# A change to a kernel

A Trainium2 kernel in Tile. Each change is traced through the code before it is run; then its result is given, and at the end why.

## The inputs

From the reference program:

~~~python
kernel_name = 'mk_seq_preln_d2_jaxref_r4_c1d18b'
~~~

The reference program's inputs, by name, type and shape:

~~~text
L0_attn_x: float32 [4, 1024, 256]
L0_attn_w_attn: float32 [256, 768]
L0_attn_b_attn: float32 [768]
L0_attn_w_proj: float32 [256, 256]
L0_attn_b_proj: float32 [256]
L0_ffn_router_w: float32 [256, 4]
L0_ffn_router_b: float32 [4]
L0_ffn_wq: float32 [4, 256, 256]
L0_ffn_bq: float32 [4, 256]
L0_ffn_wk: float32 [4, 256, 256]
L0_ffn_bk: float32 [4, 256]
L0_ffn_wv: float32 [4, 256, 256]
L0_ffn_bv: float32 [4, 256]
L0_ffn_wo: float32 [4, 256, 256]
L0_ffn_bo: float32 [4, 256]
L1_attn_Wq: float32 [256, 256]
L1_attn_Wk: float32 [256, 256]
L1_attn_Wv: float32 [256, 256]
L1_attn_Wo: float32 [256, 256]
L1_ffn_gate_w: float32 [256, 64]
L1_ffn_shared_gate_w: float32 [256, 1]
L1_ffn_shared_gate_up_w: float32 [256, 1024]
L1_ffn_shared_down_w: float32 [512, 256]
L1_ffn_expert_gate_up_w: float32 [64, 256, 256]
L1_ffn_expert_down_w: float32 [64, 128, 256]
~~~

## The kernel

This version passes the check below. Parts that the changes do not touch are left out, as marked.

~~~python
from contextlib import ExitStack
import numpy as np
import concourse.bass as bass
import concourse.tile as tile
from concourse import mybir
from concourse.masks import make_identity
from concourse._compat import with_exitstack
F32 = mybir.dt.float32
BF16 = mybir.dt.bfloat16
U32 = mybir.dt.uint32
I32 = mybir.dt.int32
AF = mybir.ActivationFunctionType
ALU = mybir.AluOpType
AX = mybir.AxisListType
PSUM = bass.MemoryType.PSUM
DRAM = bass.MemoryType.DRAM
P = 128
B, T, C = 4, 1024, 256
H, HD = 16, 16
VW = HD + 1
NG = 4
NT = T // P
NTOK = B * T
E0 = 4
E1, TOPK, CAP = 64, 8, 128
I1, IS = 128, 512
EPS = 1e-5
NEG = -1.0e12
# ... lines 29 to 44 stand in the diff
        nc = self.nc
        self.const = ctx.enter_context(tc.tile_pool(name="const", bufs=1))
# ... lines 47 to 52 stand in the diff
            t = self.xpool.tile([P, NT, C], F32, tag=f"x{b}", name=f"x{b}")
            queue = nc.scalar if b else nc.sync
            queue.dma_start(out=t, in_=ins["x"][b].rearrange("(i p) c -> p i c", p=P))
            self.x.append(t)
        self.ident = self.const.tile([P, P], F32, tag="ident", name="ident")
# ... lines 58 to 72 stand in the diff
            nc.vector.bn_stats(st, x[:, i, :])
            nc.vector.bn_aggr(mv[:, i, :], st)
        rstd = self.small.tile([P, NT], F32, tag="rstd", name="rstd")
        nc.vector.tensor_scalar(rstd, mv[:, :, 1], EPS, None, ALU.add)
        nc.scalar.activation(rstd, rstd, AF.Sqrt)
        nc.vector.reciprocal(rstd, rstd)
        shift = self.small.tile([P, NT], F32, tag="shift", name="shift")
        nc.vector.scalar_tensor_tensor(shift, mv[:, :, 0], -1.0, rstd, ALU.mult, ALU.mult)
        for i in range(NT):
            nc.gpsimd.tensor_scalar(
                rows[:, i, 0:C], x[:, i, :], rstd[:, i : i + 1], shift[:, i : i + 1],
                ALU.mult, ALU.add,
            )
        yield
        yield
        yield
        xnT = (pool or self.npool).tile([P, 2, T], F32, tag="xnT", name="xnT")
        for h in range(2):
            pt = ps.tile([P, 2, 4, P], F32, tag="s", name="pt")
            for q in range(4):
                for c in range(2):
                    nc.tensor.transpose(
                        pt[:, c, q, :], rows[:, 4 * h + q, c * P : (c + 1) * P], self.ident
                    )
            nc.scalar.copy(
                xnT[:, :, h * 512 : (h + 1) * 512], pt.rearrange("p c q t -> p c (q t)")
            )
            if h == 0:
                yield
        self.xnT_of[b] = xnT
    def open_attention(self, ctx):
        tc, nc = self.tc, self.nc
        self.ps = ctx.enter_context(tc.tile_pool(name="ps", bufs=2, space=PSUM))
        self.ps_m = ctx.enter_context(tc.tile_pool(name="ps_m", bufs=3, space=PSUM))
        self.ps_av = ctx.enter_context(tc.tile_pool(name="ps_av", bufs=1, space=PSUM))
        self.qk = ctx.enter_context(tc.tile_pool(name="qk", bufs=3))
        self.pp = ctx.enter_context(tc.tile_pool(name="pp", bufs=6))
        self.p2 = ctx.enter_context(tc.tile_pool(name="p2", bufs=2))
        held = ctx.enter_context(tc.tile_pool(name="held", bufs=1))
# ... lines 112 to 137 left out
    def project(self, w, g, xnT, name, n=NT):
        nc = self.nc
        pt = self.ps.tile([P, 2, 512], F32, tag="s", name=name)
# ... lines 141 to 151 left out
    def project_v(self, w, xnT, v, n=NT):
# ... lines 153 to 192 left out
        first = n if n <= 4 else (n + 1) // 2
        halves = [(0, first * P)] + ([(first * P, (n - first) * P)] if n > first else [])
# ... lines 195 to 211 left out
        q, half, _ = step
# ... lines 213 to 221 left out
        width = o["nq"] * P - self.exp_from(o, kt, causal)
# ... lines 223 to 229 left out
        masks, after = [], []
# ... lines 231 to 298 left out
        pm = self.ps_m.tile([P, 512], F32, tag="t", name="pm")
# ... lines 300 to 308 left out
        first = kt == u["kts"][0]
# ... lines 310 to 335 left out
        pt = self.ps_m.tile([P, 4, 4, 32], F32, tag="t", name="py")
# ... lines 337 to 351 left out
    def project_out(self, y, wo, give, n=NT):
# ... lines 353 to 375 left out
        def give(i, m, po):
            xs = self.x[b][:, i : i + m, :]
            self.nc.vector.tensor_tensor(xs, po, xs, ALU.add)
        return give
    def run_attention(self, jobs, causal):
        with self.tc.manual_schedule(engines={mybir.EngineType.PE}):
            self._run_attention(jobs, causal)
    def _run_attention(self, jobs, causal):
        units = [u for job in jobs for u in self.units_of(job, causal)]
        ahead, behind, starts = [], [], {}
# ... lines 386 to 395 left out
        def begin(name, u, parts, now=False):
# ... lines 397 to 400 left out
        def settle(parts):
            for _ in parts:
                pass
            if parts in running:
                running.remove(parts)
# ... lines 406 to 416 left out
                u["job"]["y"] = self.p2.tile([P, NT, C], F32, tag="y", name="y", bufs=1)
            yield from parts
        def make_qk(u):
            yield from u["job"]["make_qk"](u["job"], u["g"])
        def values(u):
            yield from u["job"]["values"](u["job"])
        def finish(u):
            for o in units:
# ... lines 425 to 433 stand in the diff
                continue
            if u["g"] == 0:
                at = max(u["first"] - 24, before)
                before = u["first"]
                starts.setdefault(at, []).append(("prepare", u, prepare))
            at = max(0, u["first"] - 6)
            if held[2:]:
                at = max(at, min(u["first"], held[-3] + lead))
# ... lines 442 to 444 left out
        for tick in range(len(ahead) + lead + 4):
# ... lines 446 to 464 left out
            while late and late[0][0] <= tick:
# ... lines 466 to 469 left out
                if kt == u["kts"][-1] and half == 1:
# ... lines 471 to 474 left out
                    if u["g"] == NG - 1 and u["last"]:
                        begin("finish", u, finish(u))
                        ended.append(u["finish"])
            if b is not None and len(b[0]["es"][b[1][0]]) == 2:
                late += [(tick + 2 + h, b[0], b[1][0], h) for h in range(2)]
            for _ in range((len(running) + 3) // 4):
# ... lines 481 to 489 stand in the diff
        return t
    def load_row(self, pool, name, src):
# ... lines 492 to 494 left out
    def layer0_attn(self):
        tc, nc, ins = self.tc, self.nc, self.ins
        wp, rp = self.w1, self.r1
# ... lines 498 to 507 left out
        kc = self.p2.tile([P, T], F32, tag="kc", name="kc")
        nc.sync.dma_start(out=kc, in_=ins["pos_rows"])
        self.ffn_constants()
        jobs = []
        for b in range(B):
# ... lines 513 to 533 left out
            def finish(job, b=b):
                yield from self.project_out(job["y"], wo, self.add_to_x(b))
                yield from self.route0(b)
            jobs.append(dict(n=NT, prepare=prepare, make_qk=make_qk, values=values, finish=finish))
        self.run_attention(jobs, causal=True)
# ... lines 539 to 550 stand in the diff
        nc.sync.dma_start(out=self.rw, in_=ins["r_w"].rearrange("(c p) e -> p c e", p=P))
        self.rb = rp.tile([P, E0], F32, tag="rb", name="rb")
        nc.sync.dma_start(out=self.rb, in_=ins["r_b"].to_broadcast([P, E0]))
        self.tie = rp.tile([P, E0, E0], F32, tag="tie", name="tie")
        nc.gpsimd.memset(self.tie, 1.0)
        nc.gpsimd.affine_select(
            self.tie, self.tie, pattern=[[1, E0], [-1, E0]], compare_op=ALU.is_gt, fill=0.0, base=0,
            channel_multiplier=0,
        )
        self.f_bq = rp.tile([P, E0, NG], F32, tag="bq", name="bq")
        self.f_bk = rp.tile([P, E0, NG], F32, tag="bk", name="bk")
        nc.sync.dma_start(out=self.f_bq, in_=ins["f_bq"])
# ... lines 563 to 587 stand in the diff
            self.base, pattern=[[T, E0]], base=0, channel_multiplier=0,
            allow_small_or_imprecise_dtypes=True,
        )
        self.tiles = rp.tile([1, NT], F32, tag="tiles", name="tiles")
        nc.gpsimd.iota(
            self.tiles, pattern=[[P, NT]], base=0, channel_multiplier=0,
            allow_small_or_imprecise_dtypes=True,
        )
        self.neg = rp.tile([P, 1], F32, tag="neg", name="neg")
# ... lines 597 to 603 stand in the diff
        yield
        pl = self.ps_m.tile([P, 512], F32, tag="t", name="pl")
        lg = pl[:, 0 : NT * E0].rearrange("p (i e) -> p i e", e=E0)
# ... lines 607 to 612 left out
        pr = sm.tile([P, NT, E0], F32, tag="pr", name="pr")
# ... lines 614 to 625 left out
        mem = sm.tile([P, NT, E0], F32, tag="mem", name="mem")
        nc.vector.tensor_scalar(mem, rank, 1.5, None, ALU.is_lt)
        counts = sm.tile([P, NT + 1, E0], F32, tag="counts", name="counts")
# ... lines 629 to 634 left out
        pc = self.ps_m.tile([P, 512], F32, tag="t", name="pc")
# ... lines 636 to 647 left out
        cnt = rp.tile([P, E0], F32, tag=f"cnt{b}", name="cnt")
# ... lines 649 to 655 left out
        at = sm.tile([P, NT, E0], F32, tag="at", name="at")
# ... lines 657 to 660 left out
        dest = rp.tile([P, NT, 2], U32, tag=f"dest{b}", name="dest")
# ... lines 662 to 669 left out
        sent = []
# ... lines 671 to 684 left out
    def softmax(self, out, logits, n):
        nc = self.nc
        m = self.small.tile([P, NT], F32, tag="sm_m", name="sm_m")
        nc.vector.tensor_reduce(m, logits, AX.X, ALU.max)
        nc.vector.tensor_tensor(out, logits, m.unsqueeze(2).to_broadcast([P, NT, n]), ALU.subtract)
        nc.scalar.activation(out, out, AF.Exp)
        nc.vector.tensor_reduce(m, out, AX.X, ALU.add)
        nc.vector.reciprocal(m, m)
        nc.vector.tensor_tensor(out, out, m.unsqueeze(2).to_broadcast([P, NT, n]), ALU.mult)
    def layer0_ffn(self):
        tc, nc, ins = self.tc, self.nc, self.ins
        nf = self.small.tile([1, E0], F32, tag="nf", name="nmax")
# ... lines 697 to 699 left out
        def load(e):
            wp = self.w1
            return dict(
                q=self.load_w(wp, "wq", ins["f_wq"][e], 512),
                k=self.load_w(wp, "wk", ins["f_wk"][e], 512),
                v=self.load_w(wp, "wv", ins["f_wv"][e], C),
                o=self.load_w(wp, "wo", ins["f_wo"][e], C),
            )
        w = load(0)
        for e in range(E0):
# ... lines 710 to 715 left out
            for n in tc.Switch(count, NT + 1):
                jobs = [self.expert0(b, e, n, w, bias) for b in range(B)]
# ... lines 718 to 722 left out
                else:
                    for job in jobs:
                        for _ in job.get("then", ()):
                            pass
            w = following
    def expert0(self, b, e, n, w, bias):
# ... lines 729 to 743 stand in the diff
            xT = self.npool.tile([P, 2, T], F32, tag="xnT", name="xT")
            for h in range((n + 3) // 4):
                m = min(4, n - 4 * h)
                pt = self.ps.tile([P, 2, 4, P], F32, tag="s", name="pt")
# ... lines 748 to 776 left out
        def give(i, m, po):
            os = self.pp.tile([P, 4, C], F32, tag="e", name="os")
            nc.vector.tensor_tensor(
                os[:, 0:m], po, bias.unsqueeze(1).to_broadcast([P, m, C]), ALU.add
            )
            r0 = e * T + i * P
            nc.gpsimd.dma_start(
                out=self.xc[b][r0 : r0 + m * P, :].rearrange("(i p) c -> p i c", p=P), in_=os[:, 0:m]
            )
# ... lines 786 to 789 left out
    def combine0(self, b):
# ... lines 791 to 793 left out
        got = []
# ... lines 795 to 801 left out
        for i in range(NT):
            g = self.got.tile([P, 2, C], F32, tag="g", name="g")
            for k in range(2):
                nc.gpsimd.indirect_dma_start(
                    out=g[:, k, :], out_offset=None, in_=self.xc[b][:, :],
                    in_offset=bass.IndirectOffsetOnAxis(ap=r["dest"][:, i, k : k + 1], axis=0),
# ... lines 808 to 810 left out
            if len(got) > 2:
                add()
        yield
        while got:
            add()
            yield
# ... lines 817 to 822 stand in the diff
            wo = self.load_w(self.w1, "wo", ins["b_wo"], C)
            wqs = self.load_w(self.w1, "wq", ins["b_wqs"], 512)
            wks = self.load_w(self.w1, "wk", ins["b_wks"], 512)
            cos = wp.tile([P, T], F32, tag="cos", name="cos")
            sin = wp.tile([P, T], F32, tag="sin", name="sin")
            one = wp.tile([P, 1], F32, tag="one", name="one")
# ... lines 829 to 831 left out
            jobs = []
            for b in range(B):
# ... lines 834 to 839 left out
                def make_qk(job, g):
# ... lines 841 to 844 left out
                    for a, w, ws in ((qa, wq, wqs), (ka, wk, wks)):
                        t = self.p2.tile([P, T], F32, tag="kc", name="rot")
# ... lines 847 to 853 left out
                        nc.vector.scalar_tensor_tensor(
                            t, pb, 0.25 if a is qa else 1.0, sin, ALU.mult, ALU.mult
                        )
                        nc.gpsimd.tensor_tensor(a, a, t, ALU.add)
                        yield
                jobs.append(dict(
# ... lines 860 to 1104 stand in the diff
    k.layer1_ffn()
def _strips(w):
    w = np.asarray(w)
    out = np.zeros((*w.shape[:-1], H, 32), w.dtype)
# ... lines 1109 to 1118 left out
def _constants():
    row = np.arange(P) % 32
    pos = np.arange(T, dtype=np.float32)
    pos_rows = np.zeros((P, T), np.float32)
    pos_rows[row == ROW_BIAS] = pos
    pos_rows[row == ROW_MAX] = 1.0
    half = HD // 2
    inv = np.float32(10000.0) ** (-np.arange(0, half, dtype=np.float32) * np.float32(2.0) / np.float32(HD))
    ang = pos[None, :] * inv.astype(np.float32)[:, None]
    cos_rows = np.zeros((P, T), np.float32)
    sin_rows = np.zeros((P, T), np.float32)
    for r in range(P):
        d = r % 32
        if d < HD:
            cos_rows[r] = np.cos(ang[d // 2])
            sin_rows[r] = np.sin(ang[d // 2]) * (1.0 if d % 2 else -1.0)
# ... lines 1135 to 1142 stand in the diff
    n = {k: np.asarray(v) for k, v in i.items()}
    bq, bk = (_strips(n["L0_ffn_b" + c]) for c in "qk")
    d = dict(
# ... lines 1146 to 1158 left out
        g_w=n["L1_ffn_gate_w"], sg_w=n["L1_ffn_shared_gate_w"], sgu_w=n["L1_ffn_shared_gate_up_w"],
# ... lines 1160 to 1167 left out
    ins = {
        k: nc.dram_tensor(f"in_{k}", a.shape, mybir.dt.from_np(a.dtype), kind="ExternalInput").ap()
        for k, a in arrays.items()
    }
# ... lines 1172 to 1181 left out
~~~

## The check

Each version is built for the chip and then run in the instruction-level simulator with its race detector on. The run must end, and the outputs must be finite and agree with the reference within bounds. A version can fail by a data race, a semaphore race, a deadlock, NaN or inf, wrong values, a read of memory that it has not written, or a refusal by the build. The simulator fills memory that was never written with NaN and refuses most reads of bytes that still belong to an earlier tile. Tile gives a tile its slot at its first write; tiles of one tag take their slots in the order in which the code first writes them, while other ready work may be reordered; a deadlock over slots is found when the kernel is built.

## Change 1, to the kernel above

~~~diff
--- before.py
+++ after.py
@@ -29,16 +29,9 @@
 ROW_BIAS = 16
 ROW_MAX = 17
 GAP = 4
-XW = C + E1
+XW = C + E1 + 1
 NROW = NTOK + CAP
-def interleave(a, b):
-    streams = [s for s in (a, b) if s is not None]
-    while streams:
-        for s in list(streams):
-            try:
-                next(s)
-            except StopIteration:
-                streams.remove(s)
+NSLOT = E1 * CAP
 class Kernel:
     def __init__(self, ctx, tc, ins, out):
         self.tc, self.nc, self.ins, self.out = tc, tc.nc, ins, out
@@ -47,6 +40,7 @@
         self.xpool = ctx.enter_context(tc.tile_pool(name="x", bufs=1))
         self.npool = ctx.enter_context(tc.tile_pool(name="xnT", bufs=2))
         self.small = ctx.enter_context(tc.tile_pool(name="small", bufs=2))
+        self.sent = []
         self.x = []
         self.xnT_of = {}
         for b in range(B):
@@ -58,15 +52,12 @@
         make_identity(nc, self.ident)
         self.ones = self.const.tile([1, P], F32, tag="ones", name="ones")
         nc.gpsimd.memset(self.ones, 1.0)
-    def layernorm(self, b, ps, rows, pool):
-        for _ in self.norm(b, ps, rows, pool):
-            pass
-        return self.xnT_of[b]
+        self.z = self.const.tile([P, NTOK // P], F32, tag="z", name="z")
     def norm(self, b, ps, rows=None, pool=None):
         nc = self.nc
         x = self.x[b]
         if rows is None:
-            rows = self.rows.tile([P, NT, C], F32, tag="rows", name="rows")
+            rows = self.new_rows()
         mv = self.small.tile([P, NT, 2], F32, tag="mv", name="mv")
         for i in range(NT):
             st = self.small.tile([P, 6], F32, tag="st", name="st")
@@ -425,9 +416,10 @@
                 if o["job"] is u["job"]:
                     settle(o["divide"])
             yield from u["job"]["finish"](u["job"])
-            yield from u["job"].get("then", ())
+            if "then" in u["job"]:
+                slow.append(u["job"]["then"])
         held = []
-        ended, divides = [], []
+        ended, divides, slow = [], [], []
         before = 0
         for u in units:
             if u["k"]:
@@ -481,9 +473,13 @@
                 parts = running.pop(0)
                 if next(parts, self) is not self:
                     running.append(parts)
+            if slow and next(slow[0], self) is self:
+                slow.pop(0)
         assert not late
         while running:
             settle(running[0])
+        for parts in slow:
+            settle(parts)
     def load_w(self, pool, name, src, width):
         t = pool.tile([P, 2, width], F32, tag=name, name=name)
         self.nc.sync.dma_start(out=t, in_=src.rearrange("(c p) n -> p c n", p=P))
@@ -539,12 +535,13 @@
     def open_ffn(self, ctx):
         tc = self.tc
         self.r1 = ctx.enter_context(tc.tile_pool(name="r1", bufs=1))
-        self.rows = ctx.enter_context(tc.tile_pool(name="rows", bufs=2))
         self.got = ctx.enter_context(tc.tile_pool(name="got", bufs=3))
         self.w1 = ctx.enter_context(tc.tile_pool(name="w1", bufs=2))
         dram = ctx.enter_context(tc.tile_pool(name="d1", bufs=1, space=DRAM))
         self.xc = [dram.tile([E0 * T, C], F32, tag=f"xc{b}", name=f"xc{b}") for b in range(B)]
         self.routed = {}
+    def new_rows(self, width=C):
+        return self.rows.tile([P, NT, width], F32, tag="rows", name="rows")
     def ffn_constants(self):
         nc, ins, rp, fp = self.nc, self.ins, self.r1, self.f1
         self.rw = rp.tile([P, 2, E0], F32, tag="rw", name="rw")
@@ -563,25 +560,26 @@
         nc.sync.dma_start(out=self.f_bk, in_=ins["f_bk"])
         nc.vector.tensor_scalar(self.f_bq, self.f_bq, 0.5, None, ALU.mult)
         self.n_of = rp.tile([1, B, E0], F32, tag="n_of", name="n_of")
-        zeros = fp.tile([P, C], F32, tag="zeros", name="zeros")
-        nc.gpsimd.memset(zeros, 0.0)
+        empty = fp.tile([P, XW], F32, tag="empty", name="empty")
+        nc.gpsimd.memset(empty, 0.0)
+        nc.gpsimd.iota(
+            empty[:, XW - 1 : XW], pattern=[[0, 1]], base=NTOK, channel_multiplier=1,
+            allow_small_or_imprecise_dtypes=True,
+        )
+        zeros = empty[:, 0:C]
         for b in range(B):
             nc.sync.dma_start(
                 out=self.xc[b].rearrange("(i p) c -> p i c", p=P),
                 in_=zeros.unsqueeze(1).to_broadcast([P, E0 * NT, C]),
             )
-        self.before = rp.tile([P, P], F32, tag="before", name="before")
-        nc.gpsimd.memset(self.before, 1.0)
+        nc.sync.dma_start(
+            out=self.xs[0:NSLOT, :].rearrange("(e p) c -> p e c", p=P),
+            in_=empty.unsqueeze(1).to_broadcast([P, E1, XW]),
+        )
+        nc.sync.dma_start(out=self.out[NTOK:NROW, :], in_=zeros)
         nc.gpsimd.affine_select(
             self.before, self.before, pattern=[[1, P]], compare_op=ALU.is_gt, fill=0.0, base=0,
             channel_multiplier=-1,
-        )
-        self.allones = rp.tile([P, P], F32, tag="allones", name="allones")
-        nc.gpsimd.memset(self.allones, 1.0)
-        self.place = fp.tile([P, T], F32, tag="place", name="place")
-        nc.gpsimd.iota(
-            self.place, pattern=[[1, T]], base=0, channel_multiplier=0,
-            allow_small_or_imprecise_dtypes=True,
         )
         self.base = rp.tile([P, E0], F32, tag="base", name="base")
         nc.gpsimd.iota(
@@ -597,7 +595,7 @@
         nc.sync.dma_start(out=self.neg, in_=ins["neg_rows"])
     def route0(self, b):
         nc, rp, sm = self.nc, self.r1, self.small
-        rows = self.rows.tile([P, NT, C], F32, tag="rows", name="rows")
+        rows = self.new_rows()
         yield from self.norm(b, self.ps, rows)
         xnT = self.xnT_of[b]
         yield
@@ -729,15 +727,18 @@
         nc = self.nc
         cnt = self.routed[b]["cnt"]
         def prepare(job):
-            rows = self.rows.tile([P, NT, C], F32, tag="rows", name="xr")
+            rows = self.new_rows()
             nc.sync.dma_start(
                 out=rows[:, 0:n],
                 in_=self.xc[b][e * T : e * T + n * P, :].rearrange("(i p) c -> p i c", p=P),
             )
             kc = self.p2.tile([P, T], F32, tag="kc", name="kc")
+            nc.gpsimd.iota(
+                kc[:, 0 : n * P], pattern=[[1, n * P]], base=0, channel_multiplier=0,
+                allow_small_or_imprecise_dtypes=True,
+            )
             nc.vector.tensor_scalar(
-                kc[:, 0 : n * P], self.place[:, 0 : n * P], cnt[:, e : e + 1], self.neg,
-                ALU.is_ge, ALU.mult,
+                kc[:, 0 : n * P], kc[:, 0 : n * P], cnt[:, e : e + 1], self.neg, ALU.is_ge, ALU.mult
             )
             job["kc"] = kc
             yield
@@ -817,6 +818,7 @@
     def layer1_attn(self):
         tc, nc, ins = self.tc, self.nc, self.ins
         with tc.tile_pool(name="w2", bufs=1) as wp:
+            self.rows = wp
             wq = self.load_w(self.w1, "wq", ins["b_wq"], 512)
             wk = self.load_w(self.w1, "wk", ins["b_wk"], 512)
             wv = self.load_w(self.w1, "wv", ins["b_wv"], C)
@@ -860,245 +862,318 @@
                     n=NT, prepare=prepare, make_qk=make_qk, values=values,
                     finish=lambda job, b=b: self.project_out(job["y"], wo, self.add_to_x(b)),
                 ))
+                if b < B - 1:
+                    jobs[b]["then"] = self.route1(b, self.ps, self.ps_m, self.temporary)
             jobs[B - 1]["needs"] = self.combine0(B - 1)
             self.run_attention(jobs, causal=True)
+    def open_moe(self, ctx):
+        tc, nc, ins = self.tc, self.nc, self.ins
+        wp = self.moe = ctx.enter_context(tc.tile_pool(name="m1", bufs=1))
+        dram = ctx.enter_context(tc.tile_pool(name="dm", bufs=1, space=DRAM))
+        self.xs = dram.tile([NSLOT + NTOK * TOPK, XW], F32, tag="xs", name="xs")
+        self.xn_d = [dram.tile([P, 2, T], F32, tag=f"xn{b}", name=f"xn{b}") for b in range(B - 1)]
+        self.gw = wp.tile([P, 2, E1 + 1], F32, tag="gw", name="gw")
+        nc.sync.dma_start(
+            out=self.gw[:, :, 0:E1], in_=ins["g_w"].rearrange("(c p) e -> p c e", p=P)
+        )
+        nc.sync.dma_start(
+            out=self.gw[:, :, E1 : E1 + 1], in_=ins["sg_w"].rearrange("(c p) e -> p c e", p=P)
+        )
+        self.before = wp.tile([P, P], F32, tag="before", name="before")
+        nc.gpsimd.memset(self.before, 1.0)
+        nc.gpsimd.affine_select(
+            self.before, self.before, pattern=[[1, P]], compare_op=ALU.is_gt, fill=0.0, base=0,
+            channel_multiplier=-1,
+        )
+        self.allones = wp.tile([P, P], F32, tag="allones", name="allones")
+        nc.gpsimd.memset(self.allones, 1.0)
+        self.first = wp.tile([P, E1], F32, tag="first", name="first")
+        nc.gpsimd.iota(
+            self.first, pattern=[[CAP, E1]], base=1, channel_multiplier=0,
+            allow_small_or_imprecise_dtypes=True,
+        )
+        self.counts = wp.tile([P, NT + 1, E1], F32, tag="counts", name="counts")
+        nc.vector.memset(self.counts[:, NT, :], 0.0)
+    def temporary(self, name):
+        return self.got.tile([P, 2, C], F32, tag="g", name=name).rearrange(
+            "p k c -> p (k c)"
+        ).rearrange("p (i e) -> p i e", e=E1)
+    def route1(self, b, ps, pm, temporary):
+        nc, sm = self.nc, self.small
+        rows = self.new_rows(XW)
+        yield from self.norm(b, ps, rows)
+        xnT = self.xnT_of[b]
+        nc.gpsimd.iota(
+            rows[:, :, XW - 1], pattern=[[P, NT]], base=b * T, channel_multiplier=1,
+            allow_small_or_imprecise_dtypes=True,
+        )
+        yield
+        if b < B - 1:
+            nc.sync.dma_start(out=self.xn_d[b], in_=xnT)
+        yield
+        pr = temporary("pr")
+        for h in range(2):
+            pl = pm.tile([P, 512], F32, tag="t", name="pl")
+            lg = pl[:, 0 : 4 * (E1 + 1)].rearrange("p (i e) -> p i e", e=E1 + 1)
+            for q in range(4):
+                i = 4 * h + q
+                for c in range(2):
+                    nc.tensor.matmul(
+                        lg[:, q, :], lhsT=xnT[:, c, i * P : (i + 1) * P], rhs=self.gw[:, c, :],
+                        start=(c == 0), stop=(c == 1),
+                    )
+            nc.vector.tensor_copy(pr[:, 4 * h : 4 * h + 4, :], lg[:, :, 0:E1])
+            nc.vector.tensor_copy(self.z[:, b * NT + 4 * h : b * NT + 4 * h + 4], lg[:, :, E1])
+            yield
+        yield
+        m = sm.tile([P, NT], F32, tag="sm_m", name="sm_m")
+        wide = [P, NT, E1]
+        nc.vector.tensor_reduce(m, pr, AX.X, ALU.max)
+        nc.vector.tensor_tensor(pr, pr, m.unsqueeze(2).to_broadcast(wide), ALU.subtract)
+        nc.scalar.activation(pr, pr, AF.Exp)
+        yield
+        yield
+        nc.vector.tensor_reduce(m, pr, AX.X, ALU.add)
+        nc.vector.reciprocal(m, m)
+        nc.vector.tensor_tensor(pr, pr, m.unsqueeze(2).to_broadcast(wide), ALU.mult)
+        yield
+        mem = temporary("mem")
+        v8 = sm.tile([P, NT, TOPK], F32, tag="v8", name="v8")
+        for i in range(NT):
+            nc.vector.max(v8[:, i, :], pr[:, i, :])
+            nc.vector.match_replace(mem[:, i, :], v8[:, i, :], pr[:, i, :], -1.0)
+            if i % 4 == 3:
+                yield
+        nc.vector.tensor_scalar(mem, mem, 0.0, None, ALU.is_lt)
+        counts = self.counts
+        nc.gpsimd.tensor_copy(counts[:, 0, :], counts[:, NT, :])
+        for i in range(NT):
+            nc.gpsimd.tensor_tensor(counts[:, i + 1, :], counts[:, i, :], mem[:, i, :], ALU.add)
+        total = sm.tile([P, NT], F32, tag="total", name="total")
+        nc.vector.tensor_reduce(total, v8, AX.X, ALU.add)
+        nc.vector.reciprocal(total, total)
+        nc.vector.tensor_tensor(pr, pr, mem, ALU.mult)
+        yield
+        nc.vector.tensor_tensor(
+            rows[:, :, C : C + E1], pr, total.unsqueeze(2).to_broadcast(wide), ALU.mult
+        )
+        yield
+        yield
+        pc = pm.tile([P, 512], F32, tag="t", name="pc")
+        nc.tensor.matmul(
+            pc, lhsT=self.before, rhs=mem.rearrange("p i e -> p (i e)"), start=True, stop=False
+        )
+        nc.tensor.matmul(
+            pc, lhsT=self.allones, rhs=counts[:, 0:NT, :].rearrange("p i e -> p (i e)"),
+            start=False, stop=True,
+        )
+        pce = pc.rearrange("p (i e) -> p i e", e=E1)
+        nc.vector.scalar_tensor_tensor(mem, pce, float(CAP), mem, ALU.is_lt, ALU.mult)
+        slot = temporary("slot")
+        nc.vector.tensor_tensor(slot, pce, self.first.unsqueeze(1).to_broadcast(wide), ALU.add)
+        nc.vector.tensor_tensor(slot, slot, mem, ALU.mult)
+        yield
+        none = sm.tile([P, NT, TOPK], F32, tag="none", name="none")
+        nc.gpsimd.iota(
+            none, pattern=[[P * TOPK, NT], [P, TOPK]], base=NSLOT + 1 + b * T * TOPK,
+            channel_multiplier=1, allow_small_or_imprecise_dtypes=True,
+        )
+        s8 = sm.tile([P, NT, TOPK], F32, tag="s8", name="s8")
+        for i in range(NT):
+            nc.vector.max(s8[:, i, :], slot[:, i, :])
+        lost = sm.tile([P, NT, TOPK], F32, tag="lost", name="lost")
+        nc.vector.scalar_tensor_tensor(lost, s8, 0.5, none, ALU.is_lt, ALU.mult)
+        nc.vector.tensor_tensor(lost, lost, s8, ALU.add)
+        dest = sm.tile([P, NT, TOPK], U32, tag="dest", name="dest")
+        nc.vector.tensor_scalar(dest, lost, -1.0, None, ALU.add)
+        yield
+        yield
+        for i in range(NT):
+            for k in range(TOPK):
+                d = nc.gpsimd.indirect_dma_start(
+                    out=self.xs[:, :],
+                    out_offset=bass.IndirectOffsetOnAxis(ap=dest[:, i, k : k + 1], axis=0),
+                    in_=rows[:, i, :], in_offset=None,
+                )
+                for o in self.sent:
+                    self.tc.declare_no_dep(
+                        d.ins, o.ins, reason="a slot is one token's; the rows behind are never read"
+                    )
+                self.sent.append(d)
+                if k % 4 == 3:
+                    yield
+    def shared_half(self, b, h, xnT, os_pool, give):
+        nc, p2, ps = self.nc, self.p3, self.ps3
+        xs = xnT[:, :, h * 512 : (h + 1) * 512]
+        act = p2.tile([P, IS // P, 512], F32, tag="act", name="act")
+        for f in range(IS // P):
+            pgu = ps.tile([P, 2, 512], F32, tag="s", name="pgu")
+            for k in range(2):
+                for c in range(2):
+                    nc.tensor.matmul(
+                        pgu[:, k, :],
+                        lhsT=self.sgu[:, c, k * IS + f * P : k * IS + (f + 1) * P],
+                        rhs=xs[:, c, :],
+                        start=(c == 0),
+                        stop=(c == 1),
+                    )
+            sl = p2.tile([P, 512], F32, tag="sl", name="sl")
+            nc.scalar.activation(sl, pgu[:, 0, :], AF.Silu)
+            nc.vector.tensor_tensor(act[:, f, :], sl, pgu[:, 1, :], ALU.mult)
+            yield
+        yield
+        po = ps.tile([P, 4, C], F32, tag="s", name="po3")
+        os = p2.tile([P, 4, C], F32, tag="os", name="os")
+        for q in range(4):
+            for f in range(IS // P):
+                nc.tensor.matmul(
+                    po[:, q, :], lhsT=act[:, f, q * P : (q + 1) * P],
+                    rhs=self.sdw[:, f, :], start=(f == 0), stop=(f == IS // P - 1),
+                )
+        give(b, h, po, os)
+        yield
     def layer1_ffn(self):
         tc, nc, ins, out = self.tc, self.nc, self.ins, self.out
         with ExitStack() as ctx:
-            ps = ctx.enter_context(tc.tile_pool(name="ps3", bufs=2, space=PSUM))
-            psb = ctx.enter_context(tc.tile_pool(name="ps3b", bufs=1, space=PSUM))
+            ps = self.ps3 = ctx.enter_context(tc.tile_pool(name="ps3", bufs=2, space=PSUM))
+            pm = ctx.enter_context(tc.tile_pool(name="ps3m", bufs=4, space=PSUM))
             wp = ctx.enter_context(tc.tile_pool(name="w3", bufs=1))
-            ep = ctx.enter_context(tc.tile_pool(name="e3", bufs=4))
-            p2 = ctx.enter_context(tc.tile_pool(name="p3", bufs=2))
+            ep = ctx.enter_context(tc.tile_pool(name="e3", bufs=6))
+            p2 = self.p3 = ctx.enter_context(tc.tile_pool(name="p3", bufs=2))
             p4 = ctx.enter_context(tc.tile_pool(name="p4", bufs=4))
-            rp = ctx.enter_context(tc.tile_pool(name="r3", bufs=1))
-            xp = ctx.enter_context(tc.tile_pool(name="xnT3", bufs=B))
-            dp = ctx.enter_context(tc.tile_pool(name="d3", bufs=1, space=DRAM))
-            xd = dp.tile([NROW, XW], F32, tag="xd", name="xd")
-            gw = self.load_w(wp, "gw", ins["g_w"], E1)
-            sgw = self.load_w(wp, "sgw", ins["sg_w"], 1)
-            sgu = self.load_w(wp, "sgu", ins["sgu_w"], 2 * IS)
-            sdw = wp.tile([P, IS // P, C], F32, tag="sdw", name="sdw")
+            xp = ctx.enter_context(tc.tile_pool(name="xnT3", bufs=2))
+            sgu = self.sgu = wp.tile([P, 2, 2 * IS], F32, tag="sgu", name="sgu")
+            nc.sync.dma_start(out=sgu, in_=ins["sgu_w"].rearrange("(c p) n -> p c n", p=P))
+            sdw = self.sdw = wp.tile([P, IS // P, C], F32, tag="sdw", name="sdw")
             nc.sync.dma_start(out=sdw, in_=ins["sd_w"].rearrange("(f p) c -> p f c", p=P))
-            before = wp.tile([P, P], F32, tag="before", name="before")
-            nc.gpsimd.memset(before, 1.0)
-            nc.gpsimd.affine_select(
-                before, before, pattern=[[1, P]], compare_op=ALU.is_gt, fill=0.0, base=0,
-                channel_multiplier=-1,
-            )
-            allones = wp.tile([P, P], F32, tag="allones", name="allones")
-            nc.gpsimd.memset(allones, 1.0)
-            slots = wp.tile([P, P], F32, tag="slots", name="slots")
-            nc.gpsimd.iota(
-                slots, pattern=[[1, P]], base=1, channel_multiplier=0,
-                allow_small_or_imprecise_dtypes=True,
-            )
-            parts = wp.tile([P, NTOK // P, 3], BF16, tag="parts", name="parts")
-            nc.gpsimd.memset(parts, 1.0)
-            nc.gpsimd.iota(
-                parts[:, :, 0], pattern=[[P, NTOK // P]], base=0, channel_multiplier=0,
-                allow_small_or_imprecise_dtypes=True,
-            )
-            nc.gpsimd.iota(
-                parts[:, :, 1], pattern=[[0, NTOK // P]], base=0, channel_multiplier=1,
-                allow_small_or_imprecise_dtypes=True,
-            )
-            comb = wp.tile([3, 2], F32, tag="comb", name="comb")
-            nc.sync.dma_start(out=comb, in_=ins["comb"])
-            spare = wp.tile([P, 1], F32, tag="spare", name="spare")
-            nc.gpsimd.iota(
-                spare, pattern=[[0, 1]], base=NTOK, channel_multiplier=1,
-                allow_small_or_imprecise_dtypes=True,
-            )
-            nspare = wp.tile([P, 1], F32, tag="nspare", name="nspare")
-            nc.vector.tensor_scalar(nspare, spare, -1.0, None, ALU.mult)
-            zeros = wp.tile([P, XW], F32, tag="zeros", name="zeros")
-            nc.vector.memset(zeros, 0.0)
-            nc.sync.dma_start(out=xd[NTOK:NROW, :], in_=zeros)
-            nc.sync.dma_start(out=out[NTOK:NROW, :], in_=zeros[:, 0:C])
-            weights = {}
-            def load(e):
+            self.rows = wp
+            sig = wp.tile([P, NTOK // P], F32, tag="sig", name="sig")
+            def half(b, h):
+                r0 = b * T + h * 512
+                return out[r0 : r0 + 512, :].rearrange("(q p) c -> p q c", p=P)
+            def gated(b, h, po, os):
+                for q in range(4):
+                    k = b * NT + 4 * h + q
+                    nc.vector.scalar_tensor_tensor(
+                        os[:, q, :], po[:, q, :], sig[:, k : k + 1], self.x[b][:, 4 * h + q, :],
+                        ALU.mult, ALU.add,
+                    )
+                nc.sync.dma_start(out=half(b, h), in_=os)
+            def added(b, h, po, os):
+                k = b * NT + 4 * h
+                nc.vector.tensor_tensor(
+                    os, po, sig[:, k : k + 4].unsqueeze(2).to_broadcast([P, 4, C]), ALU.mult
+                )
+                nc.gpsimd.dma_start(out=half(b, h), in_=os, accum_op=ALU.add)
+            early = [(0, 0), (0, 1), (1, 0), (1, 1), (2, 0)]
+            later = [(2, 1), (3, 0), (3, 1)]
+            def shared(halves, give):
+                for b, h in halves:
+                    if b not in ready:
+                        if b < B - 1:
+                            ready[b] = xp.tile([P, 2, T], F32, tag="xnT", name="xnT")
+                            nc.sync.dma_start(out=ready[b], in_=self.xn_d[b])
+                        else:
+                            ready[b] = self.xnT_of[b]
+                        k = b * NT
+                        nc.scalar.activation(
+                            sig[:, k : k + NT], self.z[:, k : k + NT], AF.Sigmoid
+                        )
+                    yield from self.shared_half(b, h, ready[b], p2, give)
+            weights, tokens = {}, {}
+            def load_weights(e):
                 gu = ep.tile([P, 2, 2 * I1], F32, tag="gu", name="gu")
                 nc.sync.dma_start(out=gu, in_=ins["e_gu"][e].rearrange("(c p) f -> p c f", p=P))
                 dn = ep.tile([P, C], F32, tag="dn", name="dn")
                 nc.sync.dma_start(out=dn, in_=ins["e_dn"][e])
                 weights[e] = gu, dn
-            slot_of, xnTs = [], []
-            count = rp.tile([P, E1], F32, tag="count0", name="count0")
-            nc.vector.memset(count, 0.0)
-            psg = psb.tile([P, 512], F32, tag="psg", name="psg")
-            for b in range(B):
-                rows = p2.tile([P, NT, XW], F32, tag="rows", name="rows")
-                xnT = self.layernorm(b, ps, rows, xp)
-                xnTs.append(xnT)
-                pl = ps.tile([P, NT, E1], F32, tag="a", name="pl3")
-                for i in range(NT):
-                    xt = [xnT[:, c, i * P : (i + 1) * P] for c in range(2)]
-                    for c in range(2):
-                        nc.tensor.matmul(
-                            pl[:, i, :], lhsT=xt[c], rhs=gw[:, c, :], start=(c == 0), stop=(c == 1)
-                        )
-                    for c in range(2):
-                        k = b * NT + i
-                        nc.tensor.matmul(
-                            psg[:, k : k + 1], lhsT=xt[c], rhs=sgw[:, c, :],
-                            start=(c == 0), stop=(c == 1),
-                        )
-                pr = p2.tile([P, NT, E1], F32, tag="pr", name="pr3")
-                self.softmax(pr, pl, E1)
-                mem = p2.tile([P, NT, E1], F32, tag="mem", name="mem3")
-                v8 = p2.tile([P, NT, TOPK], F32, tag="v8", name="v8")
-                for i in range(NT):
-                    nc.vector.max(v8[:, i, :], pr[:, i, :])
-                    nc.vector.match_replace(mem[:, i, :], v8[:, i, :], pr[:, i, :], -1.0)
-                nc.vector.tensor_scalar(mem, mem, 0.0, None, ALU.is_lt)
-                total = self.small.tile([P, NT], F32, tag="total", name="total")
-                nc.vector.tensor_reduce(total, v8, AX.X, ALU.add)
-                nc.vector.reciprocal(total, total)
-                nc.vector.tensor_tensor(pr, pr, mem, ALU.mult)
-                nc.vector.tensor_tensor(
-                    rows[:, :, C:XW], pr, total.unsqueeze(2).to_broadcast([P, NT, E1]), ALU.mult
-                )
-                nc.sync.dma_start(
-                    out=xd[b * T : (b + 1) * T, :].rearrange("(i p) c -> p i c", p=P), in_=rows
-                )
-                counts = p2.tile([P, NT, E1], F32, tag="counts", name="counts")
-                for i in range(NT):
-                    nc.gpsimd.tensor_copy(counts[:, i, :], count)
-                    after = rp.tile([P, E1], F32, tag=f"count{(i + 1) % 2}", name="count")
-                    nc.gpsimd.tensor_tensor(after, count, mem[:, i, :], ALU.add)
-                    count = after
-                pc = ps.tile([P, NT, E1], F32, tag="a", name="pc")
-                pcf, memf, cntf = (t.rearrange("p i e -> p (i e)") for t in (pc, mem, counts))
-                nc.tensor.matmul(pcf, lhsT=before, rhs=memf, start=True, stop=False)
-                nc.tensor.matmul(pcf, lhsT=allones, rhs=cntf, start=False, stop=True)
-                so = rp.tile([P, NT, E1], F32, tag=f"so{b}", name="so")
-                nc.vector.scalar_tensor_tensor(so, pc, 1.0, mem, ALU.add, ALU.mult)
-                slot_of.append(so)
-            sig = wp.tile([P, NTOK // P], F32, tag="sig", name="sig")
-            nc.scalar.activation(sig, psg[:, 0 : NTOK // P], AF.Sigmoid)
-            def shared():
-                for b in range(B):
-                    for h in range(2):
-                        xs = xnTs[b][:, :, h * 512 : (h + 1) * 512]
-                        act = p2.tile([P, IS // P, 512], F32, tag="act", name="act")
-                        for f in range(IS // P):
-                            pgu = ps.tile([P, 2, 512], F32, tag="s", name="pgu")
-                            for k in range(2):
-                                for c in range(2):
-                                    nc.tensor.matmul(
-                                        pgu[:, k, :],
-                                        lhsT=sgu[:, c, k * IS + f * P : k * IS + (f + 1) * P],
-                                        rhs=xs[:, c, :],
-                                        start=(c == 0),
-                                        stop=(c == 1),
-                                    )
-                            sl = p2.tile([P, 512], F32, tag="sl", name="sl")
-                            nc.scalar.activation(sl, pgu[:, 0, :], AF.Silu)
-                            nc.vector.tensor_tensor(act[:, f, :], sl, pgu[:, 1, :], ALU.mult)
-                            yield
-                        po = ps.tile([P, 4, C], F32, tag="s", name="po3")
-                        os = p2.tile([P, 4, C], F32, tag="os", name="os")
-                        for q in range(4):
-                            i = 4 * h + q
-                            for f in range(IS // P):
-                                nc.tensor.matmul(
-                                    po[:, q, :], lhsT=act[:, f, q * P : (q + 1) * P],
-                                    rhs=sdw[:, f, :], start=(f == 0), stop=(f == IS // P - 1),
-                                )
-                            k = b * NT + i
-                            nc.vector.scalar_tensor_tensor(
-                                os[:, q, :], po[:, q, :], sig[:, k : k + 1], self.x[b][:, i, :],
-                                ALU.mult, ALU.add,
-                            )
-                        r0 = b * T + h * 512
-                        nc.sync.dma_start(
-                            out=out[r0 : r0 + 512, :].rearrange("(q p) c -> p q c", p=P), in_=os
-                        )
-                        yield
-            index = {}
-            def find(quad):
-                pi = ps.tile([P, 512], F32, tag="a", name="pi")
-                for k in range(NTOK // P):
-                    b, i = divmod(k, NT)
-                    hot = p4.tile([P, 4, P], BF16, tag="hot", name="hot")
-                    nc.vector.tensor_tensor(
-                        hot,
-                        slots.unsqueeze(1).to_broadcast([P, 4, P]),
-                        slot_of[b][:, i, 4 * quad : 4 * quad + 4].unsqueeze(2).to_broadcast([P, 4, P]),
-                        ALU.is_equal,
+            def load_tokens(e):
+                xg = ep.tile([P, XW], F32, tag="xg", name="xg")
+                nc.sync.dma_start(out=xg, in_=self.xs[e * CAP : (e + 1) * CAP, :])
+                tokens[e] = xg
+            def expert(e):
+                gu, dn = weights.pop(e)
+                xg = tokens.pop(e)
+                pt = pm.tile([P, 512], F32, tag="t", name="pt3")
+                for c in range(2):
+                    nc.tensor.transpose(
+                        pt[:, c * P : (c + 1) * P], xg[:, c * P : (c + 1) * P], self.ident
                     )
+                xT = p4.tile([P, 2 * P], F32, tag="xT", name="xT")
+                nc.scalar.copy(xT, pt[:, 0 : 2 * P])
+                idx = p4.tile([P, 1], U32, tag="idx", name="idx")
+                nc.vector.tensor_copy(idx, xg[:, XW - 1 : XW])
+                yield
+                ph = pm.tile([P, 512], F32, tag="t", name="ph")
+                for c in range(2):
                     nc.tensor.matmul(
-                        pi[0:3, :], lhsT=parts[:, k, :], rhs=hot.rearrange("p e s -> p (e s)"),
-                        start=(k == 0), stop=(k == NTOK // P - 1),
+                        ph[:, 0 : 2 * I1], lhsT=xT[:, c * P : (c + 1) * P], rhs=gu[:, c, :],
+                        start=(c == 0), stop=(c == 1),
                     )
-                    if k % 2:
-                        yield
-                found = p2.tile([3, 512], F32, tag="found", name="found")
-                nc.scalar.copy(found, pi[0:3, :])
-                pn = ps.tile([P, 512], F32, tag="a", name="pn")
+                sl = p4.tile([P, I1], F32, tag="sle", name="sle")
+                nc.scalar.activation(sl, ph[:, 0:I1], AF.Silu)
+                ac = p4.tile([P, I1], F32, tag="ace", name="ace")
+                nc.vector.tensor_tensor(ac, sl, ph[:, I1 : 2 * I1], ALU.mult)
+                yield
+                pa = pm.tile([P, 512], F32, tag="t", name="pa3")
+                nc.tensor.transpose(pa[:, 0:P], ac, self.ident)
+                aT = p4.tile([P, P], F32, tag="aT", name="aT")
+                nc.scalar.copy(aT, pa[:, 0:P])
+                yield
+                po = pm.tile([P, 512], F32, tag="t", name="poe")
+                nc.tensor.matmul(po[:, 0:C], lhsT=aT, rhs=dn, start=True, stop=True)
+                ye = p4.tile([P, C], F32, tag="ye", name="ye")
+                nc.vector.tensor_scalar(ye, po[:, 0:C], xg[:, C + e : C + e + 1], None, ALU.mult)
+                nc.gpsimd.indirect_dma_start(
+                    out=out[:, :], out_offset=bass.IndirectOffsetOnAxis(ap=idx[:, 0:1], axis=0),
+                    in_=ye, in_offset=None, compute_op=ALU.add,
+                )
+                yield
+            ready = {}
+            with tc.manual_schedule(engines={mybir.EngineType.PE}):
+                for b, h in later:
+                    nc.sync.dma_start(out=half(b, h), in_=self.x[b][:, 4 * h : 4 * h + 4, :])
+                def temporary(name):
+                    return p2.tile([P, NT, E1], F32, tag=name, name=name)
                 for e in range(4):
-                    nc.tensor.matmul(
-                        pn[:, 2 * e : 2 * e + 2], lhsT=found[:, e * P : (e + 1) * P], rhs=comb,
-                        start=True, stop=True,
-                    )
-                num = p2.tile([P, 4, 2], F32, tag="num", name="num")
-                nc.vector.tensor_copy(num, pn[:, 0:8].rearrange("p (e n) -> p e n", n=2))
-                nf = p2.tile([P, 4], F32, tag="nf", name="nf")
-                nc.vector.scalar_tensor_tensor(
-                    nf, num[:, :, 1], nspare, num[:, :, 0], ALU.mult, ALU.add
-                )
-                idx = p2.tile([P, 4], U32, tag="idx", name="idx")
-                nc.vector.tensor_scalar(idx, nf, spare, None, ALU.add)
-                index[quad] = idx
-                for e in range(4 * quad, 4 * quad + 4):
-                    load(e)
-                yield
-            def experts(quad):
-                for k in range(4):
-                    e = 4 * quad + k
-                    gu, dn = weights.pop(e)
-                    at = index[quad][:, k : k + 1]
-                    xg = p4.tile([P, XW], F32, tag="xg", name="xg")
-                    nc.gpsimd.indirect_dma_start(
-                        out=xg, out_offset=None, in_=xd[:, :],
-                        in_offset=bass.IndirectOffsetOnAxis(ap=at, axis=0),
-                    )
-                    pt = ps.tile([P, 2, P], F32, tag="a", name="pt3")
-                    for c in range(2):
-                        nc.tensor.transpose(pt[:, c, :], xg[:, c * P : (c + 1) * P], self.ident)
-                    xT = p2.tile([P, 2, P], F32, tag="xT", name="xT")
-                    nc.scalar.copy(xT, pt)
-                    ph = ps.tile([P, 2, P], F32, tag="a", name="ph")
-                    for f in range(2):
-                        for c in range(2):
-                            nc.tensor.matmul(
-                                ph[:, f, :], lhsT=gu[:, c, f * I1 : (f + 1) * I1], rhs=xT[:, c, :],
-                                start=(c == 0), stop=(c == 1),
-                            )
-                    sl = p2.tile([P, P], F32, tag="sle", name="sle")
-                    nc.scalar.activation(sl, ph[:, 0, :], AF.Silu)
-                    ac = p2.tile([P, P], F32, tag="ace", name="ace")
-                    nc.vector.tensor_tensor(ac, sl, ph[:, 1, :], ALU.mult)
-                    po = ps.tile([P, C], F32, tag="a", name="poe")
-                    nc.tensor.matmul(po, lhsT=ac, rhs=dn, start=True, stop=True)
-                    ye = p4.tile([P, C], F32, tag="ye", name="ye")
-                    nc.vector.tensor_scalar(ye, po, xg[:, C + e : C + e + 1], None, ALU.mult)
-                    nc.gpsimd.indirect_dma_start(
-                        out=out[:, :], out_offset=bass.IndirectOffsetOnAxis(ap=at, axis=0),
-                        in_=ye, in_offset=None, compute_op=ALU.add,
-                    )
-                    yield
-            interleave(shared(), find(0))
-            for quad in range(E1 // 4):
-                interleave(experts(quad), find(quad + 1) if quad + 1 < E1 // 4 else None)
+                    load_weights(e)
+                streams = [
+                    shared(early, gated), self.route1(B - 1, ps, pm, temporary),
+                ]
+                while streams:
+                    for parts in list(streams):
+                        if next(parts, self) is self:
+                            streams.remove(parts)
+                for e in range(2):
+                    load_tokens(e)
+                rest = shared(later, added)
+                live = []
+                for step in range(E1 + 3):
+                    if step + 4 < E1:
+                        load_weights(step + 4)
+                    if step + 2 < E1:
+                        load_tokens(step + 2)
+                    if step % 3 == 0:
+                        next(rest, None)
+                    if step < E1:
+                        live.append(expert(step))
+                    for parts in live:
+                        next(parts)
+                    if step >= 3:
+                        live.pop(0)
+                for _ in rest:
+                    pass
 @with_exitstack
 def tile_kernel(ctx, tc, ins, out):
     k = Kernel(ctx, tc, ins, out)
+    k.open_moe(ctx)
     with ExitStack() as att:
         k.open_attention(att)
         k.open_ffn(att)
-        with tc.tile_pool(name="f1", bufs=1) as k.f1:
+        with (
+            tc.tile_pool(name="f1", bufs=1) as k.f1,
+            tc.tile_pool(name="rows", bufs=2) as k.rows,
+        ):
             k.layer0_attn()
             k.layer0_ffn()
         k.layer1_attn()
@@ -1135,8 +1210,7 @@
     cos_rows[row == ROW_MAX] = 1.0
     one_rows = (row == ROW_MAX).astype(np.float32)[:, None]
     neg_rows = (row == ROW_BIAS).astype(np.float32)[:, None] * np.float32(NEG)
-    comb = np.array([[1, 0], [1, 0], [0, 1]], np.float32)
-    return dict(pos_rows=pos_rows, cos_rows=cos_rows, sin_rows=sin_rows, one_rows=one_rows, neg_rows=neg_rows, comb=comb)
+    return dict(pos_rows=pos_rows, cos_rows=cos_rows, sin_rows=sin_rows, one_rows=one_rows, neg_rows=neg_rows)
 def _layout(i):
     wa, ba = np.asarray(i["L0_attn_w_attn"]), np.asarray(i["L0_attn_b_attn"])
     slopes = np.float32(2.0) ** (np.float32(-8.0 / H) * np.arange(1, H + 1, dtype=np.float32))
~~~

### Trace

1. Hunks in order.
- Constants: `XW` 320 to 321, `NSLOT` = 64·128 = 8192; `interleave` goes.
- `__init__`: list `self.sent`; SBUF tile `z` [128,32]; `layernorm` goes; `norm` uses `new_rows()`.
- `_run_attention`: `then` generators go to `slow`, advanced once per tick.
- `open_ffn`: pool `rows` moves to `tile_kernel`; `new_rows(width)` added.
- `ffn_constants`: `empty` [128,321] fills `xc`, `xs[0:8192]`, `out[4096:4224]`. The tile call and memset of `before` go, its `affine_select` stays. `allones` and `place` go.
- `route0`, `expert0`: `new_rows()`; `kc` built by iota, then in place.
- `layer1_attn`: `self.rows = wp` (bufs=1); `route1(b)` as `then` for b = 0..2.
- New `open_moe` (pools m1, dm), `temporary` (tag "g"), `route1`, `shared_half`.
- `layer1_ffn` rewritten: PSUM pools ps3 and ps3m, scatter by slot, accumulating DMAs to `out`.
- `tile_kernel`: `open_moe` first; `comb` goes.

2. Does the surviving `affine_select` read an unwritten `before`? `open_moe` runs first: `nc.gpsimd.memset(self.before, 1.0)`, then the same select. The second select keeps the same elements and fills the same ones with 0, so it is idempotent. `allones` is also set in `open_moe`. Closed.

3. Who writes what `route1` reads? `counts[:, NT, :]` is memset in `open_moe`; each call copies it to row 0 and rebuilds rows 1..8. In `rows` [128,8,321], `norm` writes 0:256, the `tensor_tensor` writes 256:320, the iota writes 320. `gw` gets columns 0:64 and 64 from two DMAs. `z` columns 8b..8b+7 come from `lg[:, :, E1]`. All are written before the read.

4. Tag "g" has 3 slots; `route1` takes `pr`, `mem`, `slot`. `pr` is last read when `rows[:, :, C:C+E1]` is written, before `slot` exists, so two are live at most. `combine0` uses the same tag with three live (`len(got) > 2`). The line that settles `needs` against `slow` is left out, so an interleave cannot be traced.

5. Tag "rows" in w2 has one slot. `slow` advances only `slow[0]`, so `route1(1)` starts after `route1(0)` has traced its 64 scatters, the last readers. Whether the layer-1 `prepare` calls `norm` with `rows=None` inside that window is in lines 834 to 839, left out.

6. PSUM. Attention is unchanged: 2×2 + 3 + 1 = 8 banks. In `layer1_ffn`, tag "s" is 1024 fp32, 2 banks, 2 bufs = 4; tag "t" is 4×1; total 8. In `lg`, q = 0..3 occupies columns 65q..65q+64, below 260; each group (c = 0, 1) ends before the next `start=True`. The Trainium skill, PSUM — Partial Sum Buffer, says such a start clears bits and leaves data. `po3` groups are likewise sequential. Closed by the loop order.

7. Slot arithmetic. `first[e]` = 1+128e; `pce` counts earlier members. `slot` = pce+1+128e for a member where pce < 128, else 0. For e = 0, pce = 0: dest 0. For e = 63, pce = 127: dest 8191. A lost entry takes `none`−1 = 8192 + 8192b + 1024i + 128k + p; at b = 3, i = 7, k = 7, p = 127 that is 40959, the last of 8192+32768 rows. Destinations are unique within and across DMAs, which backs `declare_no_dep`. That call names only scatter-to-scatter pairs; the tracked edges of the `empty` fill and of `load_tokens` on the tile `xs` are not named in it, and are assumed to hold. The old match `slots` 1..128 dropped the same overflow. Empty slots carry index 4096+p, at most 4223 < `NROW` 4224, with weight 0.

8. Expert shapes. `ph[:, 0:256]` = xTᵀ·gu is [token, 256]; `ac` [token,128]; `aT` [f, token]; `po` = aTᵀ·dn is [token,256], scaled per token by `xg[:, C+e]`. Each VectorE instruction has at most one PSUM input. Step 0 starts expert 0, step 3 gives it its fourth `next` and pops it, step 66 finishes expert 63. Live `gu` at step s: s−1..s+4, six of six; `dn`: s−3..s+4 is eight against `bufs=6`.

9. Does `dn` deadlock? At step 2, `load_weights(6)` asks for the slot of `dn[0]`, read at step 3 by `poe`. That matmul needs `xg[0]` (loaded before the loop) and `aT`; nothing traced after the stalled load on the sync queue feeds it. At step s, `dn[s+4]` needs `poe` of s−2, traced at step s+1, behind stage 1 of expert s and `next(rest)` on PE. `xg[s]` was issued at step s−2. At step 0 `rest` needs no load, since `ready[2]` exists from `early`. The chain stalls without a cycle.

10. Tag "xnT" in xp, 2 slots: `ready[0]`, `[1]`, `[2]`; the third load follows all reads of the first. `ready[3]` is `xnT_of[3]`, set by `route1(3)` before `rest`. `sig` slices are written at first use of b, before `give`. `rest` yields 6 times per half, 18 in all; `next(rest, None)` runs 23 times.

11. Writers of `out`. Spare rows: sync DMA in layer 0. `later` halves: sync DMA of `x`. `early` halves: sync DMA in `gated`. Then expert scatters with `compute_op=ALU.add` over `out[:, :]` and `added` with `accum_op=ALU.add` on GpSimd, the legal queue for accumulation. The Trainium skill, DMA: Bandwidth & Descriptors, warns that an accumulating DMA beside another access of the same bytes loses writes, and that one queue does not order two DMAs. In trace order `added(2,1)` comes at step 15, between the scatters of experts 11 and 12. No `declare_no_dep` names these instructions, and each expert scatter names all of `out`, so the tracked write edges chain every one. Every row is initialised before step 3's first scatter.

12. SBUF. Added during layer 0: gw 520 B, `first` 256 B, `counts` 2304 B, `z` 128 B, `empty` +260 B, and small-pool tags v8, none, s8, lost, dest, 5×256×2 = 2560 B; `place` (4096 B) leaves. In layer 1 the `rows` pool (2×8192 B) is closed and one 10272 B tile replaces it. Left-out pools prevent a total. `layer1_ffn` falls: xnT3 from four to two 8 KiB slots.

13. Timing of `then`. `combine0` in `layer0_ffn` now runs one step per tick and is settled at the end by `for parts in slow`. In layer 1, `combine0(B-1)` is `needs`, unchanged. `route1(b)` is appended after `finish`, so its `norm` reads the updated `x[b]`. Its `xnT` shares npool's two slots with attention and is copied to `xn_d[b]`; its PE readers follow within a few ticks. The release of attention's `xnT` lies in left-out lines.

14. Weighing. No fault follows from the printed lines. The possible ones, in order: a slot deadlock at build on "rows", "g" or "xnT" in layer-1 attention, decided in left-out lines; a space refusal; a race on `xs`. The riskiest new access is the unordered scatter into `xs`, closed by the disjoint `none` iota with `base=NSLOT + 1 + b * T * TOPK` and by the `is_lt` against `CAP`. The forecast is a pass, with moderate confidence.

Verdict before the run: it passes the check (chance of passing: 46 in 100).

### Result

The version passed the check. It also gave the right result on a Trainium2 chip.

## Why change 1 passed

A near version failed with a data race:

~~~text
RaceCondition: Single-core race (core 0)
WRITE(xs_88) without proper synchronization with prior op WRITE(xs_88) that updates DMASW4_49 to 416, but this WRITE only waited on DMASW4_49 >= 400. Both are SDMA packets (numbered per (queue, engine) ring, over the whole run, in the order their producers registered them): prior is packet #196 on SWDGE queue 0 (qPoolDynamic) engine 12; current is packet #197 on SWDGE queue 0 (qPoolDynamic) engine 12: same ring (engine 12), but no packet from #196 up to (not including) #197 carries DMB or WB, and a bit on the later packet itself orders nothing before it. Remedy: DMB or WB on the earlier packet [cut]
[cut]
~~~

From that version to this one:

~~~diff
--- before.py
+++ after.py
@@ -871,5 +871,5 @@
         wp = self.moe = ctx.enter_context(tc.tile_pool(name="m1", bufs=1))
         dram = ctx.enter_context(tc.tile_pool(name="dm", bufs=1, space=DRAM))
-        self.xs = dram.tile([NSLOT + P, XW], F32, tag="xs", name="xs")
+        self.xs = dram.tile([NSLOT + NTOK * TOPK, XW], F32, tag="xs", name="xs")
         self.xn_d = [dram.tile([P, 2, T], F32, tag=f"xn{b}", name=f"xn{b}") for b in range(B - 1)]
         self.gw = wp.tile([P, 2, E1 + 1], F32, tag="gw", name="gw")
@@ -891,9 +891,4 @@
         nc.gpsimd.iota(
             self.first, pattern=[[CAP, E1]], base=1, channel_multiplier=0,
-            allow_small_or_imprecise_dtypes=True,
-        )
-        self.none = wp.tile([P, 1], F32, tag="none", name="none")
-        nc.gpsimd.iota(
-            self.none, pattern=[[0, 1]], base=NSLOT + 1, channel_multiplier=1,
             allow_small_or_imprecise_dtypes=True,
         )
@@ -979,9 +974,14 @@
         nc.vector.tensor_tensor(slot, slot, mem, ALU.mult)
         yield
+        none = sm.tile([P, NT, TOPK], F32, tag="none", name="none")
+        nc.gpsimd.iota(
+            none, pattern=[[P * TOPK, NT], [P, TOPK]], base=NSLOT + 1 + b * T * TOPK,
+            channel_multiplier=1, allow_small_or_imprecise_dtypes=True,
+        )
         s8 = sm.tile([P, NT, TOPK], F32, tag="s8", name="s8")
         for i in range(NT):
             nc.vector.max(s8[:, i, :], slot[:, i, :])
         lost = sm.tile([P, NT, TOPK], F32, tag="lost", name="lost")
-        nc.vector.tensor_scalar(lost, s8, 0.5, self.none, ALU.is_lt, ALU.mult)
+        nc.vector.scalar_tensor_tensor(lost, s8, 0.5, none, ALU.is_lt, ALU.mult)
         nc.vector.tensor_tensor(lost, lost, s8, ALU.add)
         dest = sm.tile([P, NT, TOPK], U32, tag="dest", name="dest")
~~~

The place most open to failure is the scatter into `xs` in `route1`. Each `indirect_dma_start` drops its edge to every earlier scatter through `declare_no_dep`, so no tracked edge orders them, and neighbouring ones are safe only if they do not name the same row. The rule comes from the Trainium skill, DMA: Bandwidth & Descriptors: two DMAs through the same engine and queue are not ordered. The message agrees with it.

In the near version `self.none` was one value per partition, `base=NSLOT + 1`, so every dropped entry of partition p went to row 8192 + p, whichever scatter carried it. The message reports `WRITE(xs_88)` against `WRITE(xs_88)`, packets #196 and #197 on one ring, waiting for 400 where the earlier write updates to 416. It names no instructions; the pair is likely two scatters with a dropped token in the same partition.

Here `none` is built with `pattern=[[P * TOPK, NT], [P, TOPK]]` and `base=NSLOT + 1 + b * T * TOPK`, giving row 8192 + 8192b + 1024i + 128k + p, at most 40959, inside `NSLOT + NTOK * TOPK` = 40960 rows. Kept entries stay in rows 0..8191, one token each, through the `is_lt` against `CAP`. The shared rows were never read, so harm to the near version's output on a chip is not shown (not run).

The trace in hindsight. Step 7 decided it: the recount confirms distinct destinations up to 40959, the property the near version lacked. Step 11 is right in "`added(2,1)` comes at step 15, between the scatters of experts 11 and 12": `shared_half` yields five times before `give`, so `give` runs in the sixth `next(rest)`, at step 15, where expert 12 then scatters. The result settles the open doubts: no slot deadlock on "rows", "g" or "xnT", and no space refusal. Steps 4, 5, 12 and 13 rested on left-out lines; steps 7 and 11 assumed the builder's tracked edges on `xs` and `out`.

To carry over. Where `declare_no_dep` removes the ordering between indirect scatters into one DRAM tile, compute the destination row for every batch, tile, k and partition, including the dump rows for dropped entries, and confirm that no two scatters share a row.
